# Macaron block (FFN, masked attention, FFN) in raw Bass: GpSimd set-up synchronisation before the batch loop

A Trainium2 kernel in raw Bass, reviewed for correctness before it was run.

## The reference

~~~python
import numpy as np
import jax
import jax.numpy as jnp
def _softmax(x, axis=-1):
    return jax.nn.softmax(x, axis=axis)
def _gelu(x):
    return jax.nn.gelu(x, approximate=True)
def _silu(x):
    return jax.nn.silu(x)
def _sigmoid(x):
    return jax.nn.sigmoid(x)
def _layernorm(x, axis=-1, eps=1e-05):
    m = jnp.mean(x, axis=axis, keepdims=True)
    v = jnp.var(x, axis=axis, keepdims=True)
    return (x - m) / jnp.sqrt(v + eps)
def _scatter_add(tgt, idx, src, axis=0):
    return tgt.at[idx].add(src)
def _segment_sum(src, seg, n):
    return jax.ops.segment_sum(src, seg, n)
kernel_name = 'mk_macaron_d1_jaxref_r8_cb02ed'
def setup_inputs(seed: int=0):
    np.random.seed(seed)
    _w = jnp.asarray
    def _L0_attn_setup():
        import jax, jax.numpy as jnp
        import numpy as np
        import math
        NUM_HEADS = 16
        TPMS_WEIGHT = 0.3
        TWO_PI = 2.0 * math.pi
        def _tpms_mask(L, phase, threshold, temperature):
            pos = jnp.arange(L, dtype=jnp.float32) / L * TWO_PI
            pq = pos[None, :, None] + phase[:, 0][:, None, None]
            pk = pos[None, None, :] + phase[:, 1][:, None, None]
            pz = (pos[None, :, None] + pos[None, None, :]) * 0.5 + phase[:, 2][:, None, None]
            t = jax.lax.stop_gradient(threshold)
            val = jnp.sin(pq) * jnp.cos(pk) + jnp.sin(pk) * jnp.cos(pz) + jnp.sin(pz) * jnp.cos(pq) - t
            return jax.nn.sigmoid(val / (temperature + 1e-06))
        key = jax.random.key(seed)
        ks = jax.random.split(key, 8)
        B, L, H = (2, 256, 128)
        nh = NUM_HEADS
        std = 0.02
        x = jax.random.normal(ks[0], (B, L, H), dtype=jnp.float32)
        Wq = jax.random.normal(ks[1], (H, H), dtype=jnp.float32) * std
        Wk = jax.random.normal(ks[2], (H, H), dtype=jnp.float32) * std
        Wv = jax.random.normal(ks[3], (H, H), dtype=jnp.float32) * std
        Wo = jax.random.normal(ks[4], (H, H), dtype=jnp.float32) * std
        bq = jnp.zeros((H,), jnp.float32)
        bk = jnp.zeros((H,), jnp.float32)
        bv = jnp.zeros((H,), jnp.float32)
        bo = jnp.zeros((H,), jnp.float32)
        phase = jax.random.normal(ks[5], (nh, 3), dtype=jnp.float32) * 0.5
        threshold = jnp.array(0.0, jnp.float32)
        temperature = jnp.array(1.0, jnp.float32)
        return {'x': x, 'Wq': Wq, 'bq': bq, 'Wk': Wk, 'bk': bk, 'Wv': Wv, 'bv': bv, 'Wo': Wo, 'bo': bo, 'phase': phase, 'threshold': threshold, 'temperature': temperature}
    _L0_attn_in = _L0_attn_setup()
    def _L0_ffn_setup():
        import jax, jax.numpy as jnp
        import numpy as np
        BLOCK_SIZE = 32
        FP6_E2M3_MAX = 7.5
        def _build_fp6_e2m3_grid():
            vals = set()
            for bits in range(64):
                s = bits >> 5 & 1
                e = bits >> 3 & 3
                m = bits & 7
                v = m / 8.0 if e == 0 else (1.0 + m / 8.0) * 2.0 ** (e - 1)
                vals.add(-v if s else v)
            return np.array(sorted(vals), dtype=np.float32)
        _GRID = jnp.asarray(_build_fp6_e2m3_grid())
        def _nearest_on_grid(x, grid):
            idx = jnp.clip(jnp.searchsorted(grid, x), 0, grid.shape[0] - 1)
            idx_lo = jnp.maximum(idx - 1, 0)
            v_hi = grid[idx]
            v_lo = grid[idx_lo]
            return jnp.where(jnp.abs(x - v_lo) <= jnp.abs(x - v_hi), v_lo, v_hi)
        def _mx_quantize(t, eps=1e-30):
            rows, K = t.shape
            blocks = t.reshape(rows, K // BLOCK_SIZE, BLOCK_SIZE)
            scales = jnp.maximum(jnp.max(jnp.abs(blocks), axis=-1) / FP6_E2M3_MAX, eps)
            q = _nearest_on_grid(blocks / scales[..., None], _GRID)
            return (q, scales)
        key = jax.random.key(seed)
        k1, k2, k3 = jax.random.split(key, 3)
        x = jax.random.normal(k1, (8, 1024, 128), dtype=jnp.float32)
        weight = jax.random.normal(k2, (128, 128), dtype=jnp.float32) * 0.02
        bias = jax.random.normal(k3, (128,), dtype=jnp.float32) * 0.02
        return {'x': x, 'weight': weight, 'bias': bias}
    _L0_ffn_in = _L0_ffn_setup()
    _d = {'L0_attn_x': _L0_attn_in['x'], 'L0_attn_Wq': _L0_attn_in['Wq'], 'L0_attn_bq': _L0_attn_in['bq'], 'L0_attn_Wk': _L0_attn_in['Wk'], 'L0_attn_bk': _L0_attn_in['bk'], 'L0_attn_Wv': _L0_attn_in['Wv'], 'L0_attn_bv': _L0_attn_in['bv'], 'L0_attn_Wo': _L0_attn_in['Wo'], 'L0_attn_bo': _L0_attn_in['bo'], 'L0_attn_phase': _L0_attn_in['phase'], 'L0_attn_threshold': _L0_attn_in['threshold'], 'L0_attn_temperature': _L0_attn_in['temperature'], 'L0_ffn_weight': _L0_ffn_in['weight'], 'L0_ffn_bias': _L0_ffn_in['bias']}
    _x0 = _d['L0_attn_x']
    _d['L0_attn_x'] = jax.random.normal(jax.random.fold_in(jax.random.key(seed), 1), (16, 512, 128), dtype=_x0.dtype)
    del _x0
    return _d
def reference(L0_attn_x, L0_attn_Wq, L0_attn_bq, L0_attn_Wk, L0_attn_bk, L0_attn_Wv, L0_attn_bv, L0_attn_Wo, L0_attn_bo, L0_attn_phase, L0_attn_threshold, L0_attn_temperature, L0_ffn_weight, L0_ffn_bias):
    def _L0_attn_ref(x, Wq, bq, Wk, bk, Wv, bv, Wo, bo, phase, threshold, temperature):
        import jax, jax.numpy as jnp
        import numpy as np
        import math
        NUM_HEADS = 16
        TPMS_WEIGHT = 0.3
        TWO_PI = 2.0 * math.pi
        def _tpms_mask(L, phase, threshold, temperature):
            pos = jnp.arange(L, dtype=jnp.float32) / L * TWO_PI
            pq = pos[None, :, None] + phase[:, 0][:, None, None]
            pk = pos[None, None, :] + phase[:, 1][:, None, None]
            pz = (pos[None, :, None] + pos[None, None, :]) * 0.5 + phase[:, 2][:, None, None]
            t = jax.lax.stop_gradient(threshold)
            val = jnp.sin(pq) * jnp.cos(pk) + jnp.sin(pk) * jnp.cos(pz) + jnp.sin(pz) * jnp.cos(pq) - t
            return jax.nn.sigmoid(val / (temperature + 1e-06))
        B, L, H = x.shape
        nh = NUM_HEADS
        hd = H // nh
        scale = math.sqrt(hd)
        Q = (x @ Wq + bq).reshape(B, L, nh, hd).transpose(0, 2, 1, 3)
        K = (x @ Wk + bk).reshape(B, L, nh, hd).transpose(0, 2, 1, 3)
        V = (x @ Wv + bv).reshape(B, L, nh, hd).transpose(0, 2, 1, 3)
        scores = jnp.einsum('bhqd,bhkd->bhqk', Q, K) / scale
        mask = _tpms_mask(L, phase, threshold, temperature)
        scores = scores + TPMS_WEIGHT * jnp.log(mask + 1e-06)[None]
        attn = jax.nn.softmax(scores, axis=-1)
        out = jnp.einsum('bhqk,bhkd->bhqd', attn, V)
        out = out.transpose(0, 2, 1, 3).reshape(B, L, H)
        return out @ Wo + bo
    def _L0_ffn_ref(x, weight, bias):
        import jax, jax.numpy as jnp
        import numpy as np
        BLOCK_SIZE = 32
        FP6_E2M3_MAX = 7.5
        def _build_fp6_e2m3_grid():
            vals = set()
            for bits in range(64):
                s = bits >> 5 & 1
                e = bits >> 3 & 3
                m = bits & 7
                v = m / 8.0 if e == 0 else (1.0 + m / 8.0) * 2.0 ** (e - 1)
                vals.add(-v if s else v)
            return np.array(sorted(vals), dtype=np.float32)
        _GRID = jnp.asarray(_build_fp6_e2m3_grid())
        def _nearest_on_grid(x, grid):
            idx = jnp.clip(jnp.searchsorted(grid, x), 0, grid.shape[0] - 1)
            idx_lo = jnp.maximum(idx - 1, 0)
            v_hi = grid[idx]
            v_lo = grid[idx_lo]
            return jnp.where(jnp.abs(x - v_lo) <= jnp.abs(x - v_hi), v_lo, v_hi)
        def _mx_quantize(t, eps=1e-30):
            rows, K = t.shape
            blocks = t.reshape(rows, K // BLOCK_SIZE, BLOCK_SIZE)
            scales = jnp.maximum(jnp.max(jnp.abs(blocks), axis=-1) / FP6_E2M3_MAX, eps)
            q = _nearest_on_grid(blocks / scales[..., None], _GRID)
            return (q, scales)
        batch_shape = x.shape[:-1]
        in_features = x.shape[-1]
        x2 = x.astype(jnp.float32).reshape(-1, in_features)
        w2 = weight.astype(jnp.float32)
        xq, xs = _mx_quantize(x2)
        wq, ws = _mx_quantize(w2)
        xd = (xq * xs[..., None]).reshape(x2.shape)
        wd = (wq * ws[..., None]).reshape(w2.shape)
        out = xd @ wd.T + bias
        return out.reshape(*batch_shape, -1)
    x = L0_attn_x
    x = x + 0.5 * _L0_ffn_ref(_layernorm(x, axis=-1), L0_ffn_weight, L0_ffn_bias)
    x = x + _L0_attn_ref(_layernorm(x, axis=-1), L0_attn_Wq, L0_attn_bq, L0_attn_Wk, L0_attn_bk, L0_attn_Wv, L0_attn_bv, L0_attn_Wo, L0_attn_bo, L0_attn_phase, L0_attn_threshold, L0_attn_temperature)
    x = x + 0.5 * _L0_ffn_ref(_layernorm(x, axis=-1), L0_ffn_weight, L0_ffn_bias)
    return x
_drawn_inputs = setup_inputs
def setup_inputs(seed=0):
    import zlib
    import numpy as np
    out = dict(_drawn_inputs(seed))
    spreads = {'L0_attn_bq': (0.0, 0.8),
     'L0_attn_bk': (0.0, 0.8),
     'L0_attn_bv': (0.0, 0.379),
     'L0_attn_bo': (0.0, 0.1)}
    factors = {'L0_attn_Wq': 8.0,
     'L0_attn_Wk': 8.0,
     'L0_attn_Wv': 8.0,
     'L0_attn_Wo': 2.906,
     'L0_attn_phase': 8.0,
     'L0_ffn_bias': 2.934}
    for name, (base, spread) in spreads.items():
        noise = np.random.default_rng([zlib.crc32(name.encode()), seed]).standard_normal(out[name].shape)
        drawn = base * np.exp(spread * noise) if base else spread * noise
        out[name] = jnp.asarray(drawn.astype(out[name].dtype))
    for name, factor in factors.items():
        out[name] = (out[name] * factor).astype(out[name].dtype)
    return out
~~~

## The kernel before

This version failed with a data race:

~~~text
RaceCondition: Serialization hazard (Pool instruction with Q7 core 0 writing SBUF partitions 96-111 then Pool instruction with Q7 core 6 writing SBUF partitions 96-111): the earlier instruction is Pool instruction #13 and engine Pool is only synchronized with Pool instructions through #12 when the current instruction issues; two Q7 cores both reading, or both writing, the same 16 SBUF partitions at the same time can corrupt data and hang the Pool engine (seen on trn2 hardware). Make the Pool engine wait for the earlier instruction's completion before it issues the current one.
Earlier instruction:
I-506 :  PL Memset wait:S[pads_set]>=1 out=[dt.bfloat16@QKS_set+790528:[[8192, 2], [1, 4096]]] mode=Const constant=16256  update:S[pads_set]++1
Current instruction:
I-509 :  PL TensorTensor wait:S[quant0]>=4 out=[dt.float32@XA_set:[[1024, 128], [1, 512]]] in=[dt.float32@XA_set:[[1024, 128], [1, 512]], dt.float32@BFH_set:[[128, 128], [0, 4], [1, 128]]] op=AluOpType.add  update:S[xa_biased]++1
~~~

~~~python
import math
from contextlib import ExitStack
import numpy as np
import concourse.bass as bass
from concourse import mybir
ALU = mybir.AluOpType
ACT = mybir.ActivationFunctionType
AX = mybir.AxisListType
F32 = mybir.dt.float32
BF16 = mybir.dt.bfloat16
F8 = mybir.dt.float8e4
NH, HD = 16, 8
B, L, H = 16, 512, 128
T = L // 128
HG = NH // 4
NBLK = 4
BLK = H // NBLK
STEPS = HG * T * 2
PAIRS = HG * T
NE = 4
FUNCS = 6
TERMS = [(0, 0), (0, 1), (1, 0), (1, 1), (0, 2), (2, 0)]
QK_ROWS = 96
ALL_ROWS = QK_ROWS + 2
FP6_MAX = 7.5
F8_SHIFT = 2.0 ** 6
WHOLE = 1.5 * 2.0 ** 23
TWO_PI = 2.0 * math.pi
PI_A, PI_B = 6.28125, 0.0019350051879882812
PI_C = TWO_PI - PI_A - PI_B
K_STAT, K_LNEXP, K_NEWTON, K_QUANT = 2 * T + 1, 2, 4, T + 8
K_STACK = 2 * len(TERMS) * 16
N_CONSTS = 4 + 1 + 3 + 2 * HG + 4
POOL_STEPS = [i for i in range(STEPS) if i % 8 in (1, 4, 6)]
VE_STEPS = [i for i in range(STEPS) if i not in POOL_STEPS]
def macaron_kernel(nc, x, Wq, bq, Wk, bk, Wv, bv, Wo, bo, phase, threshold, temperature,
                   w_ffn, b_ffn, pos, out):
    with ExitStack() as ctx:
        def sb(name, shape, dt):
            return ctx.enter_context(nc.sbuf_tensor(name, shape, dt))
        def ps(name, shape):
            return ctx.enter_context(nc.psum_tensor(name, shape, F32))
        MASK = sb("MASK", [128, HG, T, 4, L], F32)
        E = sb("E", [128, NE, 2, L], F32)
        QKS = sb("QKS", [128, 2, 2, 4, L], BF16)
        QP = sb("QP", [128, 3, L], BF16)
        KP = sb("KP", [128, 3, L], BF16)
        QF = sb("QF", [128, L], F32)
        KF = sb("KF", [128, L], F32)
        VX = sb("VX", [128, 2, T, NH, HD + 1], F32)
        XA = sb("XA", [128, 2, T, H], F32)
        XB = sb("XB", [128, 2, T, H], F32)
        XC = [sb(f"XC{f}", [128, T, H], F32) for f in range(2)]
        Q8 = [sb(f"Q8{f}", [128, T, H], F8) for f in range(2)]
        XDT = [sb(f"XDT{f}", [128, L], F32) for f in range(2)]
        XNT = sb("XNT", [128, L], F32)
        OTS = sb("OTS", [128, L], F32)
        AT = sb("AT", [128, T, H], F32)
        ATT = sb("ATT", [128, L], F32)
        WDT, WQ, WK, WV, WO = (sb(n, [128, H], F32) for n in ("WDT", "WQ", "WK", "WV", "WO"))
        IDENT = sb("IDENT", [128, 128], F32)
        IDB = sb("IDB", [128, 128], BF16)
        BFH, BV, BO = (sb(n, [128, H], F32) for n in ("BFH", "BV", "BO"))
        BQK = sb("BQK", [128, 2], F32)
        CON = sb("CON", [128, 8], F32)
        PH = sb("PH", [NH, 3], F32)
        THR = sb("THR", [NH, 1], F32)
        TEMP = sb("TEMP", [128, 2], F32)
        ST = sb("ST", [128, 3, T, 6], F32)
        MV = sb("MV", [128, 3, T, 2], F32)
        VE = sb("VE", [128, 3, T], F32)
        RS = sb("RS", [128, 3, 4, T], F32)
        SC = sb("SC", [128, 2, 4, T, NBLK], F32)
        RD = sb("RD", [128, T, 4], F32)
        MX = sb("MX", [128, 4, T], F32)
        MXN = sb("MXN", [128, 4, T], F32)
        MXB = sb("MXB", [128, 2, 4, T], BF16)
        CT = sb("CT", [32, 128], BF16)
        QS, KS = QKS[:, 0], QKS[:, 1]
        room = MASK[:, :, :, :, :].rearrange("p a b c l -> p (a b c l)")
        TA = room[0:NH, 0:8 * L].rearrange("p (i l) -> p i l", l=L)
        TK = room[0:NH, 8 * L:16 * L].rearrange("p (i l) -> p i l", l=L)
        FQ = room[0:NH, 16 * L:22 * L].rearrange("p (i l) -> p i l", l=L)
        FK = room[0:NH, 22 * L:28 * L].rearrange("p (i l) -> p i l", l=L)
        FQP = room[0:NH, 28 * L:37 * L].bitcast(BF16).rearrange("p (a i l) -> p a i l", a=3, l=L)
        FKP = room[0:NH, 37 * L:46 * L].bitcast(BF16).rearrange("p (a i l) -> p a i l", a=3, l=L)
        POS = room[0:NH, 46 * L:47 * L]
        QM = E[:, :, :, :].rearrange("p a b l -> p (a b l)").bitcast(BF16)\
            .rearrange("p (h l) -> p h l", l=L)
        KM = QKS[:, :, :, :, :].rearrange("p a b h l -> p (a b h) l")
        S_PS = ps("S_PS", [128, 2, 2, L])
        O_PS = ps("O_PS", [128, L])
        P_PS = ps("P_PS", [128, L])
        R_PS = ps("R_PS", [128, L])
        F_PS = ps("F_PS", [128, L])
        s = {}
        for n in """consts_in w_permuted pads_set vx_ones ones_set con_set o_zero ident_made
                w_grid w_turned bias_halved
                trig_v trig_args sines trig_funcs trig_in temp_ready val_ready sigmoids ln_mask mask_ready
                x_in xa_biased xn_ready xnt_ready q_psum k_psum v_psum q_hi k_hi q_f k_f
                q_r1 k_r1 q_mid k_mid q_lo k_lo v_ready
                stack_in max_scores max_found max_parts max_turned max_row shift_in
                st_ready e_ready m_ve m_pool pv_done o_copied o_turned o_rd o_normed
                at_turned at_copied y_psum xa_bo x_after xb_biased out_sent xn_turned""".split():
            s[n] = ctx.enter_context(nc.semaphore(n))
        for n, k in [("stats", 3), ("lnexp", 3), ("rstd", 3), ("quant", 2), ("xd_turned", 2),
                     ("xd_copied", 2), ("ffn_psum", 2), ("ffn_added", 2)]:
            for i in range(k):
                s[f"{n}{i}"] = ctx.enter_context(nc.semaphore(f"{n}{i}"))
        def wait(eng, name, value):
            if isinstance(value, int) and value <= 0:
                return
            eng.wait_ge(s[name], value)
        class Count:
            def __init__(self, eng, name, before=0):
                self.eng, self.sem, self.n = eng, s[name], before
            def __call__(self, ins, wait=True):
                ins.then_inc(self.sem, 1)
                self.n = self.n + 1
                if wait:
                    self.eng.wait_ge(self.sem, self.n)
        def for_batches(engine, body):
            body(0, 0)
            body(1, 1)
            with engine.Fori(1, B // 2) as i:
                body(2 * i, 0)
                body(2 * i + 1, 1)
        def tile_of(step):
            hg, kb, half = step // (2 * T), step // 2 % T, step % 2
            return MASK[:, hg, kb, 2 * half:2 * half + 2, :]
        def masked(eng, g, step):
            if step in POOL_STEPS:
                wait(eng, "m_pool", g * len(POOL_STEPS) + POOL_STEPS.index(step) + 1)
            else:
                wait(eng, "m_ve", g * len(VE_STEPS) + VE_STEPS.index(step) + 1)
        def by_block(a):
            return a.rearrange("p (b k) -> p b k", k=BLK)
        def blocks(a, n=NBLK):
            return a[:, :, None].to_broadcast((128, n, BLK))
        block = ctx.enter_context(nc.Block())
        @block.sync
        def _(sp):
            def const(dst, src, slow=False):
                sp.dma_start(dst, src, allow_slow_non_contiguous=slow).then_inc(s["consts_in"], 16)
            const(POS, pos)
            const(PH[:, :], phase)
            const(THR[:, :], threshold.rearrange("(a o) -> a o", o=1).to_broadcast((NH, 1)))
            const(TEMP[:, 0:1], temperature.rearrange("(a o) -> a o", o=1).to_broadcast((128, 1)))
            const(XC[0][:, 0, :], w_ffn)
            for dst, src in ((BFH, b_ffn), (BV, bv), (BO, bo)):
                const(dst[:, :], src.rearrange("(a n) -> a n", a=1).to_broadcast((128, H)))
            for i, src in ((0, bq), (1, bk)):
                v = src.rearrange("(g h d) -> g d h", g=HG, d=HD)
                for g in range(HG):
                    const(BQK[32 * g:32 * g + 32, i:i + 1], v[g], slow=True)
            for dst, src in ((XNT[:, 0:H], Wq), (XNT[:, H:2 * H], Wk), (WV[:, :], Wv), (WO[:, :], Wo)):
                const(dst, src)
            wait(sp, "trig_funcs", 1)
            for i, (a, b) in enumerate(TERMS):
                for f in range(FUNCS):
                    r = i * FUNCS + f
                    sp.dma_start(QM[r:r + 1, :, :], FQP[:, a, f, :]).then_inc(s["trig_in"], 16)
                    sp.dma_start(KM[r:r + 1, :, :], FKP[:, b, f, :]).then_inc(s["trig_in"], 16)
            def load_x(g, par):
                wait(sp, "x_after", g - 1)
                sp.dma_start(XA[:, par, :, :], x.rearrange("b (t p) h -> b p t h", p=128)[g])\
                  .then_inc(s["x_in"], 16)
            def load_stack(g, hg):
                slot = hg % 2
                wait(sp, "pads_set", 2)
                wait(sp, "st_ready", g * STEPS + (hg - 1) * 2 * T)
                if hg == 0:
                    wait(sp, "q_lo", g + 1)
                    wait(sp, "k_lo", g + 1)
                    wait(sp, "q_mid", g + 1)
                    wait(sp, "k_mid", g + 1)
                for i, (a, b) in enumerate(TERMS):
                    for S, P, part in ((QS, QP, a), (KS, KP, b)):
                        sp.dma_start(S[HD * i:HD * i + HD, slot, :, :],
                                     P[32 * hg:32 * hg + 32, part, :])\
                          .then_inc(s["stack_in"], 16)
            def load_shift(g, hg):
                wait(sp, "max_row", g * HG + hg + 1)
                sp.dma_start(QS[QK_ROWS:ALL_ROWS, hg % 2, :, :], CT[:, :]).then_inc(s["shift_in"], 16)
            def store(g, par):
                wait(sp, "ffn_added1", g + 1)
                sp.dma_start(out.rearrange("b (t p) h -> b p t h", p=128)[g], XB[:, par, :, :])\
                  .then_inc(s["out_sent"], 16)
            def body(g, par):
                load_x(g, par)
                for hg in range(HG):
                    load_stack(g, hg)
                    load_shift(g, hg)
                store(g, par)
            for_batches(sp, body)
            wait(sp, "out_sent", 16 * B)
        @block.gpsimd
        def _(pool):
            for m in (IDENT, IDB):
                pool.memset(m[:, :], 0.0).then_inc(s["ident_made"], 1)
            wait(pool, "ident_made", 2)
            for m in (IDENT, IDB):
                pool.affine_select(out=m[:, :], in_=m[:, :], compare_op=ALU.not_equal, fill=1.0, base=0,
                                   pattern=[[-1, 128]], channel_multiplier=1).then_inc(s["ident_made"], 1)
            wait(pool, "consts_in", 16 * N_CONSTS)
            for W, at in ((WQ, 0), (WK, H)):
                pool.tensor_copy(W[:, :].rearrange("p (g d h) -> p g d h", g=HG, d=HD),
                                 XNT[:, at:at + H].rearrange("p (g h d) -> p g d h", g=HG, d=HD))\
                    .then_inc(s["w_permuted"], 1)
            wait(pool, "val_ready", STEPS)
            pool.memset(QKS[:, :, :, :, :], 0.0).then_inc(s["pads_set"], 1)
            wait(pool, "pads_set", 1)
            pool.memset(KS[QK_ROWS:ALL_ROWS, :, :, :], 1.0).then_inc(s["pads_set"], 1)
            def add_bias(X, bias, name):
                pool.tensor_tensor(X, X, bias[:, None, :].to_broadcast((128, T, H)), ALU.add)\
                    .then_inc(s[name], 1)
            def splits(g):
                for F_, P_, q in ((QF, QP, "q"), (KF, KP, "k")):
                    wait(pool, f"{q}_f", g + 1)
                    wait(pool, f"{q}_hi", g + 1)
                    pool.tensor_tensor(F_[:, :], F_[:, :], P_[:, 0, :], ALU.subtract)\
                        .then_inc(s[f"{q}_r1"], 1)
                    wait(pool, f"{q}_mid", g + 1)
                    wait(pool, f"{q}_r1", g + 1)
                    pool.tensor_tensor(P_[:, 2, :], F_[:, :], P_[:, 1, :], ALU.subtract)\
                        .then_inc(s[f"{q}_lo"], 1)
            def mask_step(g, step):
                wait(pool, "e_ready", g * STEPS + step + 1)
                e = E[:, step % NE, :, :]
                pool.tensor_tensor(e, e, tile_of(step), ALU.mult).then_inc(s["m_pool"], 1)
            def body(g, par):
                wait(pool, "quant0", g * K_QUANT + T)
                add_bias(XA[:, par, :, :], BFH, "xa_biased")
                wait(pool, "xn_ready", (g + 1) * T)
                add_bias(XA[:, par, :, :], BO, "xa_bo")
                splits(g)
                wait(pool, "mask_ready", HG)
                for step in POOL_STEPS:
                    mask_step(g, step)
                wait(pool, "quant1", g * K_QUANT + T)
                add_bias(XB[:, par, :, :], BFH, "xb_biased")
            wait(pool, "bias_halved", 1)
            for_batches(pool, body)
        @block.scalar
        def _(act):
            wait(act, "trig_args", 1)
            act.activation(TK[:, :, :], TA[:, :, :], ACT.Sin).then_inc(s["sines"], 1)
            wait(act, "trig_in", 16 * 2 * FUNCS * len(TERMS))
            wait(act, "temp_ready", 2)
            for t in range(STEPS):
                wait(act, "val_ready", t + 1)
                act.activation(tile_of(t), S_PS[:, t % 2, :, :], ACT.Sigmoid, scale=TEMP[:, 1:2])\
                   .then_inc(s["sigmoids"], 1)
            wait(act, "con_set", 2)
            for hg in range(HG):
                m = MASK[:, hg, :, :, :]
                wait(act, "sigmoids", (hg + 1) * 2 * T)
                act.activation(m, m, ACT.Ln, bias=CON[:, 1:2]).then_inc(s["ln_mask"], 1)
                wait(act, "ln_mask", hg + 1)
                act.activation(m, m, ACT.Exp, scale=0.3).then_inc(s["mask_ready"], 1)
            def lnexp(g, k):
                wait(act, f"stats{k}", (g + 1) * K_STAT)
                wait(act, f"rstd{k}", g * K_NEWTON)
                act.activation(RS[:, k, 0, :], VE[:, k, :], ACT.Ln).then_inc(s[f"lnexp{k}"], 1)
                wait(act, f"lnexp{k}", g * K_LNEXP + 1)
                act.activation(RS[:, k, 1, :], RS[:, k, 0, :], ACT.Exp, scale=-0.5)\
                   .then_inc(s[f"lnexp{k}"], 1)
            def copy(dst, src, name):
                act.activation(dst, src, ACT.Copy).then_inc(s[name], 1)
            def xd_copy(g, f):
                wait(act, f"xd_turned{f}", g + 1)
                wait(act, f"ffn_psum{f}", g)
                copy(XDT[f][:, :], (P_PS, F_PS)[f][:, :], f"xd_copied{f}")
            def xnt_copy(g):
                wait(act, "xn_turned", g + 1)
                wait(act, "v_psum", g)
                copy(XNT[:, :], P_PS[:, :], "xnt_ready")
            def hi_part(g, q):
                P_, i, scale = (QP, 0, HD ** -0.5) if q == "q" else (KP, 1, 1.0)
                wait(act, f"{q}_psum", g + 1)
                wait(act, "stack_in", g * HG * K_STACK)
                act.activation(P_[:, 0, :], P_PS[:, :], ACT.Identity, bias=BQK[:, i:i + 1], scale=scale)\
                   .then_inc(s[f"{q}_hi"], 1)
            def exp_step(g, step):
                wait(act, "st_ready", g * STEPS + step + 1)
                wait(act, "pv_done", g * PAIRS + step // 2 - 1)
                act.activation(E[:, step % NE, :, :], S_PS[:, step % 2, :, :], ACT.Exp)\
                   .then_inc(s["e_ready"], 1)
            def o_copy(g, hg):
                wait(act, "pv_done", g * PAIRS + (hg + 1) * T)
                wait(act, "o_turned", g * HG + hg)
                copy(OTS[:, :], O_PS[:, :], "o_copied")
            def max_copy(g, hg):
                wait(act, "max_turned", g * HG + hg + 1)
                wait(act, "shift_in", 16 * (g * HG + hg))
                copy(CT[:, :], R_PS[0:32, :].bitcast(BF16)[:, 0:128], "max_row")
            def at_copy(g):
                wait(act, "at_turned", g + 1)
                wait(act, "y_psum", g)
                copy(ATT[:, :], F_PS[:, :], "at_copied")
            wait(act, "bias_halved", 2)
            def body(g, par):
                lnexp(g, 0)
                xd_copy(g, 0)
                lnexp(g, 1)
                xnt_copy(g)
                hi_part(g, "q")
                hi_part(g, "k")
                for hg in range(HG):
                    max_copy(g, hg)
                    for step in range(hg * 2 * T, (hg + 1) * 2 * T):
                        exp_step(g, step)
                    o_copy(g, hg)
                at_copy(g)
                lnexp(g, 2)
                xd_copy(g, 1)
            for_batches(act, body)
        @block.vector
        def _(ve):
            for i, v in ((0, 1e-5), (1, 1e-6)):
                ve.memset(CON[:, i:i + 1], v).then_inc(s["con_set"], 1)
            ve.memset(O_PS[:, :], 0.0).then_inc(s["o_zero"], 1)
            ve.memset(VX[:, :, :, :, :], 1.0).then_inc(s["vx_ones"], 1)
            wait(ve, "consts_in", 16 * N_CONSTS)
            trig = [(0, 1.0, 0), (0, 1.0, 1), (1, 1.0, 0), (1, 1.0, 1), (2, 0.5, 0), (2, 0.5, 1),
                    (None, 0.5, 0), (None, 0.5, 1)]
            arg = []
            for i, (p, f, c) in enumerate(trig):
                if p is None:
                    ve.tensor_scalar(TA[:, i, :], POS, f, None, ALU.mult).then_inc(s["trig_v"], 1)
                else:
                    ve.tensor_scalar(TA[:, i, :], POS, f, PH[:, p:p + 1], ALU.mult, ALU.add)\
                      .then_inc(s["trig_v"], 1)
            n = Count(ve, "trig_v", len(trig))
            wait(ve, "trig_v", n.n)
            for i, (p, f, c) in enumerate(trig):
                if c:
                    n(ve.tensor_scalar(TA[:, i, :], TA[:, i, :], math.pi / 2, None, ALU.add))
            n(ve.tensor_scalar(TK[:, :, :], TA[:, :, :], 1.0 / TWO_PI, WHOLE, ALU.mult, ALU.add))
            n(ve.tensor_scalar(TK[:, :, :], TK[:, :, :], WHOLE, None, ALU.subtract))
            for c in (PI_A, PI_B, PI_C):
                n(ve.scalar_tensor_tensor(out=TA[:, :, :], in0=TK[:, :, :], scalar=-c, in1=TA[:, :, :],
                                          op0=ALU.mult, op1=ALU.add))
            ve.tensor_scalar(TA[:, :, :], TA[:, :, :], 3.1415925, -3.1415925, ALU.min, ALU.max)\
              .then_inc(s["trig_args"], 1)
            m = Count(ve, "temp_ready")
            m(ve.tensor_scalar(TEMP[:, 1:2], TEMP[:, 0:1], 1e-6, None, ALU.add))
            m(ve.reciprocal(TEMP[:, 1:2], TEMP[:, 1:2]))
            wait(ve, "sines", 1)
            SQ, CQ, SK, CK, SA, CA, SB, CB = (TK[:, i, :] for i in range(8))
            TT = ve.tensor_tensor
            for ins in (ve.tensor_copy(FQ[:, 0, :], SQ), ve.tensor_copy(FQ[:, 1, :], CA),
                        ve.tensor_scalar(FQ[:, 2, :], SA, -1.0, None, ALU.mult),
                        TT(FQ[:, 3, :], CQ, SA, ALU.mult), TT(FQ[:, 4, :], CQ, CA, ALU.mult),
                        ve.tensor_scalar(FQ[:, 5, :], SQ, 0.0, THR[:, 0:1], ALU.mult, ALU.subtract),
                        ve.tensor_copy(FK[:, 0, :], CK), TT(FK[:, 1, :], SK, CB, ALU.mult),
                        TT(FK[:, 2, :], SK, SB, ALU.mult), ve.tensor_copy(FK[:, 3, :], CB),
                        ve.tensor_copy(FK[:, 4, :], SB),
                        ve.tensor_scalar(FK[:, 5, :], SQ, 0.0, 1.0, ALU.mult, ALU.add)):
                n(ins, wait=False)
            wait(ve, "trig_v", n.n)
            for F_, P_ in ((FQ, FQP), (FK, FKP)):
                for part in range(3):
                    n(ve.tensor_copy(P_[:, part, :, :], F_[:, :, :]))
                    if part < 2:
                        n(TT(F_[:, :, :], F_[:, :, :], P_[:, part, :, :], ALU.subtract))
            ve.sem_inc(s["trig_funcs"], 1)
            S0, S1, S2 = SC[:, 0, 0, 0, :], SC[:, 0, 0, 1, :], SC[:, 0, 1, 0, :]
            W, Y, Z, Q = (XC[0][:, i, :] for i in range(4))
            Z8, SAME, GAP, D = (XC[1][:, i, :] for i in range(4))
            w = Count(ve, "w_grid")
            w(ve.tensor_reduce(S0, by_block(W), AX.X, ALU.max, apply_absolute_value=True))
            w(ve.tensor_scalar(S2, S0, 1.0 / FP6_MAX, 1e-30, ALU.mult, ALU.max))
            w(ve.reciprocal(S1, S2))
            w(TT(by_block(Y), by_block(W), blocks(S1), ALU.mult))
            w(ve.tensor_scalar(Q8[0][:, 0, :], Y, 1.0 / F8_SHIFT, None, ALU.mult, saturate=False))
            w(ve.tensor_scalar(Q, Q8[0][:, 0, :], F8_SHIFT, None, ALU.mult))
            w(ve.scalar_tensor_tensor(out=Z, in0=Y, scalar=2.0, in1=Q, op0=ALU.mult, op1=ALU.subtract))
            w(ve.tensor_scalar(Q8[0][:, 1, :], Z, 1.0 / F8_SHIFT, None, ALU.mult, saturate=False))
            w(ve.tensor_scalar(Z8, Q8[0][:, 1, :], F8_SHIFT, None, ALU.mult))
            w(TT(SAME, Z8, Z, ALU.is_equal))
            w(TT(GAP, Q, Z, ALU.subtract))
            w(ve.scalar_tensor_tensor(out=D, in0=GAP, scalar=0.0, in1=SAME, op0=ALU.max, op1=ALU.mult))
            w(TT(Z8, Q, D, ALU.subtract))
            w(TT(by_block(SAME), by_block(Z8), blocks(S2), ALU.mult))
            wait(ve, "w_turned", 1)
            w(ve.tensor_scalar(WDT[:, :], P_PS[:, 0:H], 0.5, None, ALU.mult))
            ve.tensor_scalar(BFH[:, :], BFH[:, :], 0.5, None, ALU.mult).then_inc(s["bias_halved"], 1)
            ve.tensor_scalar(BQK[:, 0:1], BQK[:, 0:1], HD ** -0.5, None, ALU.mult)\
              .then_inc(s["bias_halved"], 1)
            wait(ve, "bias_halved", 2)
            def stats(g, k, X):
                n = Count(ve, f"stats{k}", g * K_STAT)
                for t in range(T):
                    n(ve.bn_stats(ST[:, k, t, :], X[:, t, :]), wait=t == T - 1)
                for t in range(T):
                    n(ve.bn_aggr(MV[:, k, t, :], ST[:, k, t, :]), wait=t == T - 1)
                wait(ve, f"lnexp{k}", g * K_LNEXP)
                n(ve.tensor_scalar(VE[:, k, :], MV[:, k, :, 1], 1e-5, None, ALU.add))
            def rstd(g, k):
                wait(ve, f"lnexp{k}", (g + 1) * K_LNEXP)
                n = Count(ve, f"rstd{k}", g * K_NEWTON)
                v, r, a, r2 = VE[:, k, :], RS[:, k, 1, :], RS[:, k, 2, :], RS[:, k, 3, :]
                n(TT(a, r, r, ALU.mult))
                n(TT(a, a, v, ALU.mult))
                n(ve.tensor_scalar(a, a, -0.5, 1.5, ALU.mult, ALU.add))
                n(TT(r2, r, a, ALU.mult))
            def quantize(g, f, X):
                k = 2 * f
                n = Count(ve, f"quant{f}", g * K_QUANT)
                wait(ve, f"xd_turned{f}", g)
                if f == 0:
                    wait(ve, "xn_turned", g)
                for t in range(T):
                    n(ve.tensor_scalar(XC[f][:, t, :], X[:, t, :], MV[:, k, t, 0:1], None, ALU.subtract),
                      wait=t == T - 1)
                top, scale, inv, back = (SC[:, f, i, :, :] for i in range(4))
                r = RS[:, k, 3, :][:, :, None].to_broadcast((128, T, NBLK))
                rows = XC[f][:, :, :].rearrange("p t (b k) -> p (t b) k", k=BLK)
                grid = Q8[f][:, :, :].rearrange("p t (b k) -> p (t b) k", k=BLK)
                n(ve.tensor_reduce(top, rows, AX.X, ALU.max, apply_absolute_value=True))
                n(TT(scale, top, r, ALU.mult))
                n(ve.tensor_scalar(scale, scale, 1.0 / FP6_MAX, 1e-30, ALU.mult, ALU.max))
                n(ve.reciprocal(inv, scale))
                n(ve.scalar_tensor_tensor(out=inv, in0=inv, scalar=1.0 / F8_SHIFT, in1=r,
                                          op0=ALU.mult, op1=ALU.mult))
                n(ve.tensor_scalar(back, scale, F8_SHIFT, None, ALU.mult))
                flat = lambda a: blocks(a.rearrange("p t b -> p (t b)"), T * NBLK)
                n(TT(grid, rows, flat(inv), ALU.mult, saturate=False))
                n(TT(rows, grid, flat(back), ALU.mult))
            def add_ffn(g, f, X):
                wait(ve, f"ffn_psum{f}", g + 1)
                wait(ve, ("xa_biased", "xb_biased")[f], g + 1)
                TT(X, (P_PS, F_PS)[f][:, :].rearrange("p (t n) -> p t n", t=T), X, ALU.add)\
                    .then_inc(s[f"ffn_added{f}"], 1)
            def norm(g, X):
                for t in range(T):
                    ve.tensor_scalar(XC[0][:, t, :], X[:, t, :], MV[:, 1, t, 0:1], RS[:, 1, 3, t:t + 1],
                                     ALU.subtract, ALU.mult).then_inc(s["xn_ready"], 1)
            def full_part(g, q):
                F_, i, scale = (QF, 0, HD ** -0.5) if q == "q" else (KF, 1, 1.0)
                wait(ve, f"{q}_psum", g + 1)
                wait(ve, f"{q}_lo", g)
                ve.tensor_scalar(F_[:, :], P_PS[:, :], scale, BQK[:, i:i + 1], ALU.mult, ALU.add)\
                  .then_inc(s[f"{q}_f"], 1)
            def mid_part(g, q):
                F_, P_ = (QF, QP) if q == "q" else (KF, KP)
                wait(ve, f"{q}_r1", g + 1)
                wait(ve, "stack_in", g * HG * K_STACK)
                ve.tensor_copy(P_[:, 1, :], F_[:, :]).then_inc(s[f"{q}_mid"], 1)
            def v_part(g, par):
                wait(ve, "v_psum", g + 1)
                wait(ve, "pv_done", (g - 1) * PAIRS)
                wait(ve, "vx_ones", 1)
                for t in range(T):
                    TT(VX[:, par, t, :, 0:HD],
                       P_PS[:, t * H:(t + 1) * H].rearrange("p (h d) -> p h d", d=HD),
                       BV[:, :].rearrange("p (h d) -> p h d", d=HD), ALU.add).then_inc(s["v_ready"], 1)
            def row_maxima(g, hg):
                wait(ve, "max_turned", g * HG + hg)
                for h in range(4):
                    wait(ve, "max_scores", (g * HG + hg) * 4 + h + 1)
                    ve.tensor_reduce(MX[:, h, :], S_PS[:, :, :, :].rearrange("p a b l -> p (a b) l"),
                                     AX.X, ALU.max).then_inc(s["max_found"], 1)
                wait(ve, "max_found", (g * HG + hg + 1) * 4)
                n = Count(ve, "max_parts", (g * HG + hg) * 3)
                n(ve.tensor_scalar(MXN[:, :, :], MX[:, :, :], -1.0, None, ALU.mult))
                n(ve.tensor_copy(MXB[:, 0, :, :], MXN[:, :, :]))
                n(TT(MXB[:, 1, :, :], MXN[:, :, :], MXB[:, 0, :, :], ALU.subtract))
            def mask_step(g, step):
                wait(ve, "e_ready", g * STEPS + step + 1)
                e = E[:, step % NE, :, :]
                TT(e, e, tile_of(step), ALU.mult).then_inc(s["m_ve"], 1)
            def o_norm(g, hg):
                wait(ve, "o_turned", g * HG + hg + 1)
                if hg == 0:
                    wait(ve, "at_turned", g)
                turned = R_PS[:, :].rearrange("p (t g r) -> p t g r", t=T, g=4)
                ve.reciprocal(RD[:, :, :], turned[:, :, :, HD]).then_inc(s["o_rd"], 1)
                wait(ve, "o_rd", g * HG + hg + 1)
                TT(AT[:, :, 32 * hg:32 * hg + 32].rearrange("p t (g d) -> p t g d", d=HD),
                   turned[:, :, :, 0:HD], RD[:, :, :, None].to_broadcast((128, T, 4, HD)), ALU.mult)\
                    .then_inc(s["o_normed"], 1)
            def add_attention(g, par):
                wait(ve, "y_psum", g + 1)
                wait(ve, "xa_bo", g + 1)
                wait(ve, "out_sent", 16 * (g - 1))
                TT(XB[:, par, :, :], F_PS[:, :].rearrange("p (t n) -> p t n", t=T), XA[:, par, :, :],
                   ALU.add).then_inc(s["x_after"], 1)
            def body(g, par):
                wait(ve, "x_in", 16 * (g + 1))
                stats(g, 0, XA[:, par])
                rstd(g, 0)
                quantize(g, 0, XA[:, par])
                add_ffn(g, 0, XA[:, par, :, :])
                wait(ve, "ffn_added0", g + 1)
                stats(g, 1, XA[:, par])
                rstd(g, 1)
                norm(g, XA[:, par])
                full_part(g, "q")
                mid_part(g, "q")
                full_part(g, "k")
                mid_part(g, "k")
                v_part(g, par)
                wait(ve, "mask_ready", HG)
                for hg in range(HG):
                    row_maxima(g, hg)
                    for step in range(hg * 2 * T, (hg + 1) * 2 * T):
                        if step in VE_STEPS:
                            mask_step(g, step)
                    o_norm(g, hg)
                add_attention(g, par)
                wait(ve, "x_after", g + 1)
                stats(g, 2, XB[:, par])
                rstd(g, 2)
                quantize(g, 1, XB[:, par])
                add_ffn(g, 1, XB[:, par, :, :])
            for_batches(ve, body)
        @block.tensor
        def _(pe):
            wait(pe, "ident_made", 4)
            wait(pe, "w_grid", 14)
            pe.transpose(P_PS[:, 0:H], XC[1][:, 1, :], IDENT[:, :]).then_inc(s["w_turned"], 1)
            wait(pe, "trig_in", 16 * 2 * FUNCS * len(TERMS))
            n = FUNCS * len(TERMS)
            for t in range(STEPS):
                hg, kb, half = t // (2 * T), t // 2 % T, t % 2
                wait(pe, "sigmoids", t - 1)
                for j in range(2):
                    h = 4 * hg + 2 * half + j
                    mm = pe.matmul(S_PS[:, t % 2, j, :], KM[0:n, h, 128 * kb:128 * kb + 128],
                                   QM[0:n, h, :], start=True, stop=True)
                mm.then_inc(s["val_ready"], 1)
            wait(pe, "w_grid", 15)
            wait(pe, "sigmoids", STEPS)
            def turn(dst, src, name):
                for t in range(T):
                    mm = pe.transpose(dst[:, 128 * t:128 * t + 128], src[:, t, :], IDENT[:, :])
                mm.then_inc(s[name], 1)
            def rows_product(dst, lhsT, rhs, name):
                for t in range(T):
                    mm = pe.matmul(dst[:, 128 * t:128 * t + 128], lhsT[:, 128 * t:128 * t + 128], rhs[:, :],
                                   start=True, stop=True)
                mm.then_inc(s[name], 1)
            def turn_xd(g, f):
                wait(pe, f"quant{f}", (g + 1) * K_QUANT)
                if f == 0:
                    wait(pe, "v_ready", T * g)
                else:
                    wait(pe, "x_after", g + 1)
                turn((P_PS, F_PS)[f], XC[f], f"xd_turned{f}")
            def ffn(g, f):
                wait(pe, f"xd_copied{f}", g + 1)
                rows_product((P_PS, F_PS)[f], XDT[f], WDT, f"ffn_psum{f}")
            def turn_xn(g):
                wait(pe, "xn_ready", (g + 1) * T)
                wait(pe, "ffn_added0", g + 1)
                turn(P_PS, XC[0], "xn_turned")
            def project(g):
                wait(pe, "xnt_ready", g + 1)
                wait(pe, "w_permuted", 2)
                pe.matmul(P_PS[:, :], WQ[:, :], XNT[:, :], start=True, stop=True).then_inc(s["q_psum"], 1)
                wait(pe, "q_f", g + 1)
                wait(pe, "q_hi", g + 1)
                pe.matmul(P_PS[:, :], WK[:, :], XNT[:, :], start=True, stop=True).then_inc(s["k_psum"], 1)
                wait(pe, "k_f", g + 1)
                wait(pe, "k_hi", g + 1)
                rows_product(P_PS, XNT, WV, "v_psum")
            def max_scores(g, hg):
                slot = hg % 2
                wait(pe, "stack_in", (g * HG + hg + 1) * K_STACK)
                wait(pe, "e_ready", g * STEPS + hg * 2 * T)
                for h in range(4):
                    wait(pe, "max_found", (g * HG + hg) * 4 + h)
                    for qb in range(T):
                        mm = pe.matmul(S_PS[:, qb // 2, qb % 2, :], QS[0:QK_ROWS, slot, h, 128 * qb:128 * qb + 128],
                                       KS[0:QK_ROWS, slot, h, :], start=True, stop=True)
                    mm.then_inc(s["max_scores"], 1)
                wait(pe, "max_parts", (g * HG + hg + 1) * 3)
                wait(pe, "o_normed", g * HG + hg)
                pe.transpose(R_PS[0:32, :].bitcast(BF16)[:, 0:128],
                             MXB[:, :, :, :].rearrange("p j h t -> p (j h t)"), IDB[:, :])\
                  .then_inc(s["max_turned"], 1)
            def scores(g, step):
                hg, kb, half = step // (2 * T), step // 2 % T, step % 2
                if step % (2 * T) == 0:
                    wait(pe, "max_found", (g * HG + hg + 1) * 4)
                    wait(pe, "shift_in", 16 * (g * HG + hg + 1))
                wait(pe, "e_ready", g * STEPS + step - 1)
                for j in range(2):
                    h = 2 * half + j
                    mm = pe.matmul(S_PS[:, step % 2, j, :], KS[0:ALL_ROWS, hg % 2, h, 128 * kb:128 * kb + 128],
                                   QS[0:ALL_ROWS, hg % 2, h, :], start=True, stop=True)
                mm.then_inc(s["st_ready"], 1)
            def weighted(g, par, pair):
                hg, kb = pair // T, pair % T
                if pair == 0:
                    wait(pe, "v_ready", (g + 1) * T)
                if kb == 0:
                    wait(pe, "o_zero", 1)
                    wait(pe, "o_copied", g * HG + hg)
                masked(pe, g, 2 * pair)
                masked(pe, g, 2 * pair + 1)
                for j in range(4):
                    mm = pe.matmul(O_PS[32 * j:32 * j + HD + 1, :], VX[:, par, kb, 4 * hg + j, :],
                                   E[:, (2 * pair + j // 2) % NE, j % 2, :], start=kb == 0, stop=kb == T - 1)
                mm.then_inc(s["pv_done"], 1)
            def turn_o(g, hg):
                wait(pe, "o_copied", g * HG + hg + 1)
                wait(pe, "o_normed", g * HG + hg)
                wait(pe, "max_row", g * HG + hg + 1)
                for t in range(T):
                    mm = pe.transpose(R_PS[:, 128 * t:128 * t + 128], OTS[:, 128 * t:128 * t + 128], IDENT[:, :])
                mm.then_inc(s["o_turned"], 1)
            def turn_at(g):
                wait(pe, "o_normed", (g + 1) * HG)
                wait(pe, "ffn_added1", g)
                turn(F_PS, AT, "at_turned")
            def out_product(g):
                wait(pe, "at_copied", g + 1)
                rows_product(F_PS, ATT, WO, "y_psum")
            def body(g, par):
                turn_xd(g, 0)
                ffn(g, 0)
                turn_xn(g)
                project(g)
                for hg in range(HG):
                    max_scores(g, hg)
                    for step in range(hg * 2 * T, (hg + 1) * 2 * T):
                        scores(g, step)
                        if step % 2 and step % (2 * T) > 1:
                            weighted(g, par, step // 2 - 1)
                    weighted(g, par, (hg + 1) * T - 1)
                    turn_o(g, hg)
                turn_at(g)
                out_product(g)
                turn_xd(g, 1)
                ffn(g, 1)
            for_batches(pe, body)
_INS = ["L0_attn_x", "L0_attn_Wq", "L0_attn_bq", "L0_attn_Wk", "L0_attn_bk", "L0_attn_Wv", "L0_attn_bv",
        "L0_attn_Wo", "L0_attn_bo", "L0_attn_phase", "L0_attn_threshold", "L0_attn_temperature",
        "L0_ffn_weight", "L0_ffn_bias"]
def kernel(**inputs):
    import concourse.bacc as _bacc
    from concourse import mybir as _mybir
    from concourse.bass_utils import run_bass_kernel_spmd as _run
    nc = _bacc.Bacc("TRN2", target_bir_lowering=False, num_devices=1)
    arrays, args = {}, []
    def give(name, a):
        arrays[name] = a
        args.append(nc.dram_tensor(name, a.shape, _mybir.dt.from_np(a.dtype), kind="ExternalInput").ap())
    for name in _INS:
        a = np.ascontiguousarray(inputs[name])
        give(f"in_{name}", a.reshape(1) if a.ndim == 0 else a)
    rows = (np.arange(L, dtype=np.float32) / np.float32(L) * np.float32(TWO_PI)).astype(np.float32)
    give("in_pos", np.ascontiguousarray(np.broadcast_to(rows, (NH, L))))
    args.append(nc.dram_tensor("out_dram", (B, L, H), F32, kind="ExternalOutput").ap())
    macaron_kernel(nc, *args)
    r = _run(nc, [arrays], core_ids=[0])
    return r.results[0]["out_dram"]
~~~

## The change

The kernel runs a macaron transformer block over 16 batches: a half-weight FP6-quantised FFN, 16-head attention with a TPMS mask, and a second half-weight FFN. Work is spread over all five engines with hand-written semaphores. GpSimd clears the stacked Q/K buffer and writes two rows of ones at partitions 96-97 before it enters the batch loop. The edit makes GpSimd wait for both memsets to complete before its first per-batch bias add, so that two Q7 cores never work on partitions 96-111 at the same time.

~~~diff
--- before.py
+++ after.py
@@ -238,8 +238,9 @@
                 for step in POOL_STEPS:
                     mask_step(g, step)
                 wait(pool, "quant1", g * K_QUANT + T)
                 add_bias(XB[:, par, :, :], BFH, "xb_biased")
+            wait(pool, "pads_set", 2)
             wait(pool, "bias_halved", 1)
             for_batches(pool, body)
         @block.scalar
         def _(act):
~~~

## The check

The check is the build for the chip, then a run in the instruction-level simulator with its race detector on. The run must end, and the outputs must be finite and agree with the reference within bounds. The ways it can end:

A. it passes
B. a data race: two accesses to the same memory (SBUF, PSUM or DRAM) that nothing orders, a PSUM bank conflict among them
C. a semaphore race: a wait that different increments can meet, or an increment or clear that is not ordered with a wait and can change what the wait sees
D. deadlock or hang: instructions wait on each other for ever, whether the build finds the cycle, the simulator stops, or the run times out
E. NaN or inf turns up in an output or on the way
F. wrong values: finite, but they differ from the reference by more than the check allows
G. a read of memory that was never written or still holds another tile's data, or an access out of bounds
H. the build refuses the kernel: no space, an operand or instruction that the hardware rules do not allow, or a check of the builder such as low-precision accumulation
I. the chip stops the program with an error

## The review, before the run

**The edited place.** `pads_set` is incremented only by two Pool memsets, and `wait(pool, "pads_set", 1)` orders the second after the first. The value therefore reaches 2 and the new wait cannot block.

The memset of `KS[QK_ROWS:ALL_ROWS]` is the only Pool instruction that does not start at partition 0. Every other one covers 128 partitions from 0, so core k always serves the same 16 partitions. Once #13 is awaited, no second pair of this kind remains. Pool issues no DMA.

**Counts over all trips.**
- `stats` is 4+4+1 = 9 = `K_STAT`. `quant` is 4+8 = 12 = `K_QUANT`. `rstd` is 4 and `lnexp` is 2.
- `stack_in` is 12 DMAs x 16 = 192 per head group. `m_pool` is 12 and `m_ve` is 20 per batch, which makes 32 steps.
- `Fori(1, 8)` gives g = 2..15, and the final `out_sent` wait is 256.

**Reuse of buffers.**
- `E` has four slots. `pv_done >= g*16 + step//2 - 1` covers the pair that used the slot four steps earlier.
- `S_PS`: `e_ready >= g*32 + step - 1` frees the slot of step-2. The row maxima are fenced by `max_found` and `e_ready`.
- `QKS` slots: `st_ready >= g*32 + (hg-1)*8` covers hg-2, also across batches (g*32-8 for hg 0). `load_shift(hg)` follows `max_row`, which follows PE's `stack_in` wait, so two stack loads never overlap.
- `QP`/`KP` rewrites wait for `stack_in >= g*768`. Pool's low part inherits that through `q_mid`.
- `P_PS`, `R_PS`, `F_PS`: each producer waits for the last reader (`v_ready`, `o_normed` with `max_row`, `ffn_added1` with `x_after`).
- `XA`: Pool adds BFH after `quant0 >= g*12+4`, when every VectorE read is finished. It adds BO after `xn_ready`.
- `XNT` first holds the raw Wq and Wk. ScalarE's first overwrite follows Pool's copies through `xa_biased`, `ffn_added0` and `xn_turned`.

**Progress.** PE's q, k and v projections, the Pool splits and VectorE's mid parts form a chain without a cycle. The interleave of `scores` and `weighted` lags by one pair, which four `E` slots allow.

**Initialisation.** QKS rows 48-95 are zeroed. `O_PS` is zeroed before the full 128-row copy. The four accumulation groups in `O_PS` sit in separate quadrants, so their start flags do not disturb each other. The `VX` ones column is set once and not overwritten.

**Numerics.** Dividing by 64 puts the FP6 grid on the fp8 grid: spacing 1/8 below 2, top value 7.5. Weight ties are moved to the lower value. Six bf16 product terms keep the scores close to fp32. The per-query shift cancels in the softmax. The mask enters as exp(0.3 ln(m+1e-6)), as in the reference. The denominator cannot vanish because the mask is at least about 0.047.

**Least trusted.** `hi_part` on ScalarE and `full_part` on VectorE both start on `q_psum` (then `k_psum`) and read the whole of `P_PS`. Nothing orders the two reads. The Trainium skill's PSUM page says reads by two engines of one bank and quadrant also collide. If the detector counts read against read, this fails in batch 0. No data hazard exists between them, since PE waits for both `q_f` and `q_hi`.

**Second doubt.** VectorE waits `out_sent >= 16*(g-1)`, and store g-1 adds to the same semaphore. At g = 2 the wait is for 16, and store 0 and store 1 each add 16. SP never waits for `out_sent` between stores. Store g-2 was issued about a batch earlier than store g-1, so the order holds in time, but no wait of SP on `out_sent` proves it.

The first doubt is not closed by a line of code. Both depend on how strict the detector is. The rest is consistently fenced, and the handled weight ties point to a mature kernel.

A 0.55, B 0.24, C 0.10, D 0.02, E 0.01, F 0.05, G 0.01, H 0.01, I 0.01

Forecast: A

## The result

The version failed with a data race.

~~~text
PsumBankConflict: PSUM bank conflict (core 0): Activation READ(P_PS) and the earlier DVE READ(P_PS) both use PSUM bank 5, partitions 0-31, and nothing orders them: the earlier instruction is DVE instruction #107 and engine Activation is only synchronized with DVE instructions through #106. Two engines may not access one 2048-byte PSUM bank within the same 32-partition quadrant at the same time, reads included and whether or not their bytes overlap (here partitions 0-127 on DVE and 0-127 on Activation): the bank is one single-ported RAM per partition and the hardware does not arbitrate. On trn2 the NEFF runs to completion and NRT reports TRAINIUM_NC_ERROR_TYPE_PSUM_COLLISION (NRT_EXEC_COMPLETED_WITH_ERR, code 1004), a colliding read can return corrupted data and a colliding Activation or DVE write is mostly dropped; measured for every pairing of a PE write, an Activation read or write and a DVE read or write in one block, clean across quadrants and across banks. Order the two with a semaphore wait, or put them on different banks. (neuron-cc's scheduler fences such pairs, in a pass concourse does not run; Tile serializes the accesses to each PSUM bank.)
Prior Instruction I-1889 : DVE TensorScalarPtr wait:S[q_psum]>=1 out=[dt.float32@QF_set:[[512, 128], [1, 512]]] in=[dt.float32@P_PS_set:[[512, 128], [1, 512]], 0.3535533905932738, dt.float32@BQK_set:[[2, 128], [1, 1]]] op0=AluOpType.mult reverse0=False op1=AluOpType.add reverse1=False apply_transpose=False is_tensor_scalar_addr=False is_scalar_tensor_tensor=False is_tensor_tensor_scan=False negate_second_output=False  update:S[q_f]++1
Current Instruction I-859 : ACT Activation wait:S[q_psum]>=1 out=[dt.bfloat16@QP_set:[[1536, 128], [1, 512]]] in=[dt.float32@P_PS_set:[[512, 128], [1, 512]], dt.float32@BQK_set:[[2, 128], [1, 1]], 0.3535533905932738, 0] func=ActivationFunctionType.Identity  update:S[q_hi]++1
~~~

## The repair

A later version passed the same check. Against the failing version:

~~~diff
--- before.py
+++ after.py
@@ -111,6 +111,8 @@
             if isinstance(value, int) and value <= 0:
                 return
             eng.wait_ge(s[name], value)
+        def settle(ve):
+            ve.memset(CON[:, 3:4], 0.0)
         class Count:
             def __init__(self, eng, name, before=0):
                 self.eng, self.sem, self.n = eng, s[name], before
@@ -168,12 +170,14 @@
             def load_stack(g, hg):
                 slot = hg % 2
                 wait(sp, "pads_set", 2)
-                wait(sp, "st_ready", g * STEPS + (hg - 1) * 2 * T)
+                last = g * STEPS + (hg - 1) * 2 * T
                 if hg == 0:
+                    last = last if isinstance(last, int) else sp.snap(last)
                     wait(sp, "q_lo", g + 1)
                     wait(sp, "k_lo", g + 1)
                     wait(sp, "q_mid", g + 1)
                     wait(sp, "k_mid", g + 1)
+                wait(sp, "st_ready", last)
                 for i, (a, b) in enumerate(TERMS):
                     for S, P, part in ((QS, QP, a), (KS, KP, b)):
                         sp.dma_start(S[HD * i:HD * i + HD, slot, :, :],
@@ -276,12 +280,12 @@
                 wait(act, "xn_turned", g + 1)
                 wait(act, "v_psum", g)
                 copy(XNT[:, :], P_PS[:, :], "xnt_ready")
-            def hi_part(g, q):
-                P_, i, scale = (QP, 0, HD ** -0.5) if q == "q" else (KP, 1, 1.0)
+            def full_part(g, q):
+                F_, i, scale = (QF, 0, HD ** -0.5) if q == "q" else (KF, 1, 1.0)
                 wait(act, f"{q}_psum", g + 1)
-                wait(act, "stack_in", g * HG * K_STACK)
-                act.activation(P_[:, 0, :], P_PS[:, :], ACT.Identity, bias=BQK[:, i:i + 1], scale=scale)\
-                   .then_inc(s[f"{q}_hi"], 1)
+                wait(act, f"{q}_lo", g)
+                act.activation(F_[:, :], P_PS[:, :], ACT.Identity, bias=BQK[:, i:i + 1], scale=scale)\
+                   .then_inc(s[f"{q}_f"], 1)
             def exp_step(g, step):
                 wait(act, "st_ready", g * STEPS + step + 1)
                 wait(act, "pv_done", g * PAIRS + step // 2 - 1)
@@ -305,8 +309,8 @@
                 xd_copy(g, 0)
                 lnexp(g, 1)
                 xnt_copy(g)
-                hi_part(g, "q")
-                hi_part(g, "k")
+                full_part(g, "q")
+                full_part(g, "k")
                 for hg in range(HG):
                     max_copy(g, hg)
                     for step in range(hg * 2 * T, (hg + 1) * 2 * T):
@@ -393,7 +397,9 @@
             def stats(g, k, X):
                 n = Count(ve, f"stats{k}", g * K_STAT)
                 for t in range(T):
-                    n(ve.bn_stats(ST[:, k, t, :], X[:, t, :]), wait=t == T - 1)
+                    n(ve.bn_stats(ST[:, k, t, :], X[:, t, :]), wait=False)
+                wait(ve, f"stats{k}", n.n)
+                settle(ve)
                 for t in range(T):
                     n(ve.bn_aggr(MV[:, k, t, :], ST[:, k, t, :]), wait=t == T - 1)
                 wait(ve, f"lnexp{k}", g * K_LNEXP)
@@ -425,9 +431,12 @@
                 n(ve.reciprocal(inv, scale))
                 n(ve.scalar_tensor_tensor(out=inv, in0=inv, scalar=1.0 / F8_SHIFT, in1=r,
                                           op0=ALU.mult, op1=ALU.mult))
-                n(ve.tensor_scalar(back, scale, F8_SHIFT, None, ALU.mult))
+                n(ve.tensor_scalar(back, scale, F8_SHIFT, None, ALU.mult), wait=False)
                 flat = lambda a: blocks(a.rearrange("p t b -> p (t b)"), T * NBLK)
+                wait(ve, f"quant{f}", n.n)
+                settle(ve)
                 n(TT(grid, rows, flat(inv), ALU.mult, saturate=False))
+                settle(ve)
                 n(TT(rows, grid, flat(back), ALU.mult))
             def add_ffn(g, f, X):
                 wait(ve, f"ffn_psum{f}", g + 1)
@@ -438,12 +447,11 @@
                 for t in range(T):
                     ve.tensor_scalar(XC[0][:, t, :], X[:, t, :], MV[:, 1, t, 0:1], RS[:, 1, 3, t:t + 1],
                                      ALU.subtract, ALU.mult).then_inc(s["xn_ready"], 1)
-            def full_part(g, q):
-                F_, i, scale = (QF, 0, HD ** -0.5) if q == "q" else (KF, 1, 1.0)
-                wait(ve, f"{q}_psum", g + 1)
-                wait(ve, f"{q}_lo", g)
-                ve.tensor_scalar(F_[:, :], P_PS[:, :], scale, BQK[:, i:i + 1], ALU.mult, ALU.add)\
-                  .then_inc(s[f"{q}_f"], 1)
+            def hi_part(g, q):
+                F_, P_ = (QF, QP) if q == "q" else (KF, KP)
+                wait(ve, f"{q}_f", g + 1)
+                wait(ve, "stack_in", g * HG * K_STACK)
+                ve.tensor_copy(P_[:, 0, :], F_[:, :]).then_inc(s[f"{q}_hi"], 1)
             def mid_part(g, q):
                 F_, P_ = (QF, QP) if q == "q" else (KF, KP)
                 wait(ve, f"{q}_r1", g + 1)
@@ -498,9 +506,9 @@
                 stats(g, 1, XA[:, par])
                 rstd(g, 1)
                 norm(g, XA[:, par])
-                full_part(g, "q")
+                hi_part(g, "q")
                 mid_part(g, "q")
-                full_part(g, "k")
+                hi_part(g, "k")
                 mid_part(g, "k")
                 v_part(g, par)
                 wait(ve, "mask_ready", HG)
@@ -562,10 +570,8 @@
                 wait(pe, "w_permuted", 2)
                 pe.matmul(P_PS[:, :], WQ[:, :], XNT[:, :], start=True, stop=True).then_inc(s["q_psum"], 1)
                 wait(pe, "q_f", g + 1)
-                wait(pe, "q_hi", g + 1)
                 pe.matmul(P_PS[:, :], WK[:, :], XNT[:, :], start=True, stop=True).then_inc(s["k_psum"], 1)
                 wait(pe, "k_f", g + 1)
-                wait(pe, "k_hi", g + 1)
                 rows_product(P_PS, XNT, WV, "v_psum")
             def max_scores(g, hg):
                 slot = hg % 2
~~~

## Which parts matter

Each of these was run through the same check:

- only the part of the repair at lines 114 to 114 (from `class Count:`) of the failing version: failed with a data race, as before
- only the part of the repair at lines 171 to 177 (from `wait(sp, "st_ready", g * STEPS + (hg - 1) * 2 * T)`) of the failing version: failed with a data race, as before
- only the part of the repair at lines 279 to 309 (from `def hi_part(g, q):`) of the failing version: failed with a data race, as before
- the repair without its part at lines 171 to 177 (from `wait(sp, "st_ready", g * STEPS + (hg - 1) * 2 * T)`) of the failing version: passed the check
- the repair without its part at lines 279 to 309 (from `def hi_part(g, q):`) of the failing version: deadlocked ("DeadlockException: Deadlock detected! / simulate(): machine quiescent with 50 timeline(s) still parked — deadlock: /   core 0 I-149: parked on SemWait { wait: SyncWait { sync_type: semaphore, id: 136, ant_name: Some("q_lo"), wait_mode: sem_ge_imm, wait_value: Some(1), wait_reg: None }, receive_overhead_ns: 0 }")
- the repair without its part at lines 396 to 396 (from `n(ve.bn_stats(ST[:, k, t, :], X[:, t, :]), wait=t == T - 1)`) of the failing version: passed the check

## Why

**The fault.** After the Q projection, two engines read all of `P_PS`, and both are released by the same semaphore value.

- ScalarE, `hi_part`: `wait(act, f"{q}_psum", g + 1)`, then `act.activation(P_[:, 0, :], P_PS[:, :], ...)`.
- VectorE, `full_part`: `wait(ve, f"{q}_psum", g + 1)`, then `ve.tensor_scalar(F_[:, :], P_PS[:, :], ...)`.

PE joins the two only afterwards, with `wait(pe, "q_f", g + 1)` and `wait(pe, "q_hi", g + 1)`. This protects the next matmul's write but does not order the reads against each other. `S_PS` takes four banks and `O_PS` one, so `P_PS` is bank 5, as the message says.

**The numbers.** `q_psum>=1` equals `g + 1`, so this is batch 0. Counting VectorE instructions:

- 63 come before the batch loop: 4 memsets, 18 trig-argument operations, 2 for `TEMP`, 12 factors, 10 splits, 15 `w_grid` and 2 bias scalings (waits and the bare `sem_inc` not counted).
- `stats` adds 9 (72), `rstd` 4 (76), `quantize` 12 (88) and `add_ffn` 1 (89).
- The second `stats` adds 9 (98), `rstd` 4 (102) and `norm` 4 (106).

So #107 is `full_part(g, "q")`. ScalarE's knowledge of VectorE stops at #106: PE's `turn_xn` waited `xn_ready` for the last `norm` instruction, and nothing later tells ScalarE more.

The `k` pair has the same shape. The edit to `pads_set` has no part in this. The lines stood there before it, and the run now gets past the earlier Pool hazard.

**What removes it.** Three edits work together.

- ScalarE's `hi_part` becomes `full_part`, now the only reader of `P_PS` for q and k.
- VectorE's `full_part` becomes `hi_part`, which waits `q_f` and copies `QF` from SBUF.
- VectorE's body calls `hi_part`.

This is a cure, because the second PSUM reader no longer exists. Pool's subtraction into `QF` still waits for `q_hi`, and ScalarE's next write of `QF` waits for `q_lo`. PE drops its `q_hi` and `k_hi` waits because those copies no longer touch `P_PS`. Keeping the waits looks harmless (not run).

**What the partial runs show.**

- Only lines 279 to 309: still a data race. By the code, both engines then run a `full_part` that reads `P_PS` and writes `QF` with no order between them. Both sides of the swap are needed.
- The repair without lines 279 to 309: deadlock, from a missing producer and not a cycle. ScalarE keeps `hi_part` and VectorE has lost `full_part`, so nothing increments `q_f`. In code order, PE stops at `wait(pe, "q_f", g + 1)` after the Q matmul, VectorE stops at the first wait of its new `hi_part`, and Pool stops at the `q_f` wait in `splits`. SP stops in `load_stack` at `q_lo`, which only Pool raises, after that wait. The message names this last one.
- The `st_ready`/`snap` reordering (171 to 177) has nothing to do with the fault: it fails alone, and the repair passes without it. The `settle` in `stats` (396) can also be left out and the check still passes.

**Not settled.** The `settle` calls in `quantize` were not tested by removal. The swap alone, without any `settle`, was not run. A smaller change would order this pair by making ScalarE's `hi_part` wait `{q}_f` before it reads `P_PS` (not run).

## On a chip

Yes, it can do harm: the Trainium skill's PSUM page reports that a ScalarE read overlapping a VectorE read in one bank and quadrant raised `PSUM_COLLISION` on every measured execute, with status 1004 and mostly wrong data for the colliding readers. Here both full-bank reads are released by one `q_psum` increment, so an overlap is likely; this kernel itself was not run on a chip.

## The review in hindsight

The review named the cause exactly: `hi_part` and `full_part` "both start on `q_psum`" and "Nothing orders the two reads", failing "in batch 0". It then chose A, with B at 0.24.

"If the detector counts read against read, this fails in batch 0" was right. The step that went wrong is "Both depend on how strict the detector is." Leniency was left open although two printed texts speak against it. The check lists a PSUM bank conflict among its data races. The previous version's error already objected to Q7 cores "both reading, or both writing", and the two writes it named went to different tensors, so this detector reports hazards that are not data hazards. "No data hazard exists between them" is true of the bytes but beside the point for a single-ported bank.

That "the handled weight ties point to a mature kernel" is no evidence about synchronisation. The line "each producer waits for the last reader" covers only writer against reader; for `P_PS` it leaves reader against reader open. Pairing the two `q_psum` waits settled that in the code.

The second doubt, `out_sent`, did not stop the repaired version, which leaves that wait unchanged and passes.

## What to carry to other kernels

For each PSUM bank, list every engine that touches it between two PE writes and look for an ordering between each pair, reads against reads included. A later PE wait on both readers' semaphores fences the next write, not the readers from each other. When two engines need the same matmul result, let one evacuate it to SBUF and feed the other from there, as the passing version does. When a job moves between engines, move both halves: one half alone still gave a data race, and leaving one half out left a semaphore with no producer.
